# A change to a kernel

A Trainium2 kernel in raw Bass. Each change is traced through the code before it is run; then its result is given, and at the end why.

## The inputs

From the reference program:

~~~python
kernel_name = 'mk_lm_tower_d1_tok_ids512_r4_312ec1'
~~~

The reference program's inputs, by name, type and shape:

~~~text
x: int32 [128, 128]
L0_tok_pos_table: float32 [512, 128]
L0_tok_nest_table: float32 [16, 128]
L0_tok_seg_table: float32 [8, 128]
L0_tok_W: float32 [384, 128]
L0_attn_wq: float32 [128, 8, 64]
L0_attn_bq: float32 [8, 64]
L0_attn_wk: float32 [128, 8, 64]
L0_attn_bk: float32 [8, 64]
L0_attn_wv: float32 [128, 8, 64]
L0_attn_bv: float32 [8, 64]
L0_attn_wo: float32 [8, 64, 128]
L0_attn_bo: float32 [128]
L0_ffn_router_w: float32 [8, 128]
L0_ffn_router_b: float32 [8]
L0_ffn_fc1_w: float32 [8, 512, 128]
L0_ffn_fc1_b: float32 [8, 512]
L0_ffn_fc2_w: float32 [8, 128, 256]
L0_ffn_fc2_b: float32 [8, 128]
~~~

## The kernel

This version passes the check below. Parts that the changes do not touch are left out, as marked.

~~~python
import numpy as np
import concourse.bass as bass
from concourse import mybir
from concourse.alu_op_type import AluOpType as ALU
from contextlib import ExitStack
S = 128
D = 128
HEADS, HD = 8, 64
PAIRS = HEADS // 2
NEST, SEG = 16, 8
PARTS = 3
CODES = PARTS * (NEST + SEG)
EXPERTS, HID = 8, 256
D2 = D + EXPERTS
FC1 = 2 * HID
GB = 4
OB = 2 * GB
BLK = 256
# ... lines 19 to 23 left out
W1ROW = 2 * FC1 + 4
TOPK = 2
LISTS = TOPK * EXPERTS
XBUFS = 8
WBUFS = 4
# ... lines 29 to 31 left out
LEAD = 64
SW_LEAD = 16
PER_SEQUENCE = ("project", "probsT", "mix", "scale1")
def octet_steps(octets_done):
    steps = []
# ... lines 37 to 39 left out
    for k in range(OB):
# ... lines 41 to 81 left out
        elif n == 3:
            steps.append(("residual", half + 1))
        if octets_done == 0:
            steps.extend(("pad", n) for n in ((2 * k, 2 * k + 1) if k < GB else (GB + k,)))
            steps.append(("w1_hi", k))
        if octets_done == 1:
            steps.append(("w1_lo", k))
        steps.append(("exp", k, 1))
    return steps
def last_steps():
    steps = []
    for t in (1, 2):
        for st in octet_steps(3):
            turn = OB if st[0] in PER_SEQUENCE else 2
            if st[1] + (t - 1) * turn < 0:
# ... lines 97 to 108 stand in the diff
    ACT = mybir.ActivationFunctionType
    AX = mybir.AxisListType.X
    groups = nseq // GB
    octets = nseq // OB
    U32 = mybir.dt.uint32
    NT = nseq * S
    PH = NT // BLK + EXPERTS
    R = NT + BLK
    PR = EXPERTS * (R + BLK)
    TRASH = LISTS + EXPERTS
    ctx = ExitStack()
    with ctx:
        def sb(name, shape, dt=F32):
            return ctx.enter_context(nc.sbuf_tensor(name, shape, dt))
        def sem(name):
            return ctx.enter_context(nc.semaphore(name))
        led = []
        def led_sem(name):
            s = sem(name)
            led.append(s)
            return s
        ident = sb("ident", [128, 128])
        causal = sb("causal", [128, 128])
        part_code = sb("part_code", [CODES, 1])
        part_mask = sb("part_mask", [CODES, PARTS])
        small = sb("small", [CODES, 4])
# ... lines 135 to 137 left out
        code_table = sb("code_table", [CODES, D2], BF16)
        w_hi = sb("w_hi", [128, 3, HEADS * HD], F32R)
        w_lo = sb("w_lo", [128, 3, HEADS * HD], F32R)
# ... lines 141 to 147 left out
        onehot = sb("onehot", [CODES, GB * S], BF16)
        h = [sb(f"h{i}", [S, GB, D2]) for i in range(2)]
        stats = sb("stats", [S, GB, 6]); moments = sb("moments", [S, GB, 2])
        var_eps = sb("var_eps", [S, GB]); rstd = sb("rstd", [S, GB]); minus_half = sb("minus_half", [S, GB])
        normed = sb("normed", [S, GB, D])
        xT_hi = [sb(f"xT_hi{i}", [D, GB * S], F32R) for i in range(2)]
        xT_lo = [sb(f"xT_lo{i}", [D, GB * S], F32R) for i in range(2)]
# ... lines 155 to 167 left out
        codes_sb = scratch(0, nseq, 2 * S, BF16).rearrange("p (a s) -> p a s", a=2)
        t_full, t_rest, t_rest2, t_acc = [scratch(0, CODES, D2) for _ in range(4)]
        t_hi, t_mid, t_lo = [scratch(0, CODES, D2, BF16) for _ in range(3)]
        w_raw = qT[0][:, 0:3]
        centre = scratch(1, 128, 128); w_embT = scratch(1, 128, 3 * D); w_oT = scratch(1, 128, HEADS * HD)
        bias_oT = scratch(1, 128, 1); bias_oTs = scratch(1, 128, S)
# ... lines 174 to 181 left out
        residual = [sb(f"residual{i}", [S, GB, D2]) for i in range(2)]
# ... lines 183 to 202 left out
        w1_parts = sb("w1_parts", [D, EXPERTS, W1ROW], F32R)
        w2 = sb("w2", [128, EXPERTS * 2 * D])
        b2_all = sb("b2_all", [S, EXPERTS * D])
        b2_now = [sb(f"b2_now{i}", [S, D]) for i in range(XBUFS)]
        table_in = sb("table_in", [S, 1])
        zeros = sb("zeros", [S, D])
        w1_now = [sb(f"w1_now{i}", [D, W1ROW], F32R) for i in range(WBUFS)]
        b1_now = [w1_now[i][:, 2 * FC1:W1ROW].bitcast(F32) for i in range(WBUFS)]
# ... lines 211 to 215 left out
        x3_hi = [xT_hi[0][:, 0:BLK], xT_hi[1][:, 0:BLK]]; x3_lo = [xT_lo[0][:, 0:BLK], xT_lo[1][:, 0:BLK]]
        gate = [masked[1][:, 4 * i:4 * i + 4].rearrange("p (a b) s -> p a (b s)", a=2) for i in range(2)]
        actT = [probsT[:, 4 * i:4 * i + 4].rearrange("p (a b) s -> p a (b s)", a=2) for i in range(2)]
        ps = ctx.enter_context(nc.psum_tensor("ps", [128, 8, 512], F32))
# ... lines 220 to 226 stand in the diff
        xhi_ready = led_sem("xhi_ready"); xlo_ready = led_sem("xlo_ready")
        qk_full = led_sem("qk_full"); qk_ready = led_sem("qk_ready"); v_full = led_sem("v_full"); v_ready = led_sem("v_ready")
# ... lines 229 to 238 left out
        p_own = sem("p_own")
# ... lines 240 to 249 left out
        scattered = [[sem(f"scattered{par}_{k}") for k in range(TOPK)] for par in range(2)]
# ... lines 251 to 257 left out
        added = [sem(f"added{i}") for i in range(XBUFS)]
        silu_in = led_sem("silu_in")
        s_w1 = sem("s_w1"); s_w2 = sem("s_w2"); s_b1 = sem("s_b1"); s_w1hi = sem("s_w1hi"); s_w1lo = sem("s_w1lo"); s_wrT = sem("s_wrT"); b2_ready = led_sem("b2_ready"); based = led_sem("based")
# ... lines 261 to 266 stand in the diff
        @block.sync
        def _(sp):
            sp.dma_start(x_raw[:], a["x"]).then_inc(s_x, 16)
# ... lines 270 to 280 stand in the diff
            sp.dma_start(bias_qk[:, 1], a["bk"]).then_inc(s_wqkv, 16)
# ... lines 282 to 292 stand in the diff
                sp.dma_start(code_rows[par][PARTS * NEST:CODES], codes_dram[1:2, bass.ds(G * GB * S, GB * S)].broadcast_to([PARTS * SEG, GB * S])).then_inc(codes_in[par], 16)
            def pad_pair(n):
# ... lines 295 to 306 left out
            def octet(o, steps):
                for st in steps:
# ... lines 309 to 328 left out
            def load_rows(k, i, j):
                sp.wait_ge(added[j], SW_LEAD + 32 * i)
                carry_wait(sp)
                first = sp.value_load(table[0:1, bass.ds(XBUFS * i + j, 1)], min_val=0, max_val=PR - BLK)
# ... lines 333 to 339 stand in the diff
                octet(o, octet_steps(2))
            octet(octets - 1, last_steps())
# ... lines 342 to 355 left out
        def _(pool):
            own = [0]
            def link(ins):
                own[0] += 1
                ins.then_inc(p_own, 1)
                pool.wait_ge(p_own, own[0])
            pool.iota(small[:, 0:1], pattern=[[0, 1]], base=0, channel_multiplier=1,
                      allow_small_or_imprecise_dtypes=True).then_inc(s_const, 1)
# ... lines 364 to 366 left out
            pool.tensor_scalar(centre[:], ident[:], -1.0 / D, None, ALU.add).then_inc(s_centre, 1)
# ... lines 368 to 390 left out
            def step(o, st):
                kind, i = st[0], st[1]
                if kind == "rstd":
# ... lines 394 to 397 left out
                    pool.tensor_scalar(var_eps[:], moments[:, :, 1], EPS, None, ALU.add).then_inc(var_ready, 1)
                    pool.wait_ge(var_ready, LEAD + G + 1)
                    pool.tensor_tensor(rstd[:], var_eps[:], minus_half[:], ALU.pow).then_inc(rstd_ready, 1)
                elif kind == "route_rstd":
# ... lines 402 to 405 left out
                    pool.tensor_scalar(var_eps2[:], moments2[:, :, 1], EPS, None, ALU.add).then_inc(var2_ready, 1)
                    pool.wait_ge(var2_ready, LEAD + G + 1)
                    pool.tensor_tensor(rstd2[:], var_eps2[:], minus_half[:], ALU.pow).then_inc(rstd2_ready, 1)
                elif kind == "route_scale":
# ... lines 410 to 414 left out
                    pool.tensor_scalar(normed2[i % 2][:, :, TOKEN:TOKEN + 1].bitcast(I32), normed2[1 - i % 2][:, :, TOKEN:TOKEN + 1].bitcast(I32),
                                       float(GB * S), None, ALU.add).then_inc(token_ready, 1)
# ... lines 417 to 424 left out
                elif kind == "scale0":
                    b, par = OB * o + i, i % 2
                    pool.wait_ge(inv0_ready, LEAD + b + 1)
                    carry_wait(pool)
                    pool.tensor_tensor(probs[par][:, 0:4], probs[par][:, 0:4], inv_sums[par][:, 0:4].unsqueeze(2).broadcast_to([S, 4, S]),
                                       ALU.mult).then_inc(scaled0, 1)
                elif kind == "w1_lo":
# ... lines 432 to 437 stand in the diff
                    pool.wait_ge(embedded_r, LEAD + G + 1)
                    pool.wait_ge(h2_ready, LEAD + GB * (G - 1))
                    pool.tensor_tensor(residual[i % 2][:], h[i % 2][:], bias_o[:].unsqueeze(1).broadcast_to([S, GB, D2]),
                                       ALU.add).then_inc(residual_ready, 1)
                elif kind == "route_ranks":
# ... lines 443 to 446 left out
                    for j in range(GB):
                        pool.tensor_tensor(filled[:, j + 1], filled[:, j], ranks[:, 1, :, j], ALU.add).then_inc(filled_step, 1)
                        pool.wait_ge(filled_step, LEAD + GB * G + j + 1)
                    pool.tensor_tensor(rows_f[:], ranks[:, 0], filled[:, 0:GB].rearrange("p j k e -> p k j e"), ALU.add).then_inc(rows_c, 1)
# ... lines 451 to 453 left out
                    pool.tensor_tensor(rows_2[:], rows_f[:], chosen[:], ALU.mult).then_inc(rows_a, 1)
# ... lines 455 to 472 left out
            for st in first_steps():
                if st[0] == "residual":
                    pool.wait_ge(s_bias_o, 1)
# ... lines 476 to 479 left out
            with pool.Fori(2, octets) as o:
                for st in octet_steps(2):
                    step(o, st)
            steps = last_steps()
            n = steps.index(("route_ranks", 1)) + 1
            for st in steps[:n]:
                step(octets - 1, st)
            pool.wait_ge(filled_next, LEAD + 2 * octets)
            pool.tensor_copy(ends[:], filled[0:1, 0].rearrange("p k e -> p (k e)")).then_inc(ends_ready, 1)
            for st in steps[n:]:
                step(octets - 1, st)
# ... lines 491 to 498 left out
                                                    y[j][:, r, 0:(PART, D)[k]], None).then_inc(added[j], 16)
        @block.scalar
# ... lines 501 to 507 stand in the diff
            nc.scalar.copy(w_o[:, :, D:D2], ps[:, KEY, 4 * EXPERTS:8 * EXPERTS].rearrange("p (c e) -> p c e", c=PAIRS)).then_inc(s_ext, 1)
# ... lines 509 to 518 stand in the diff
                act.wait_ge(h2_full, LEAD + n - 1)
                nc.scalar.copy(x3_hi[z], ps[:, XB[z], 0:BLK]).then_inc(x3hi_ready, 1)
            def weights(n, j, e):
                act.wait_ge(actT_ready, LEAD + 2 * (n - WBUFS + 1))
                carry_wait(act)
                act.dma_start(w1_now[j % WBUFS][:].bitcast(F32), w1_parts[:, bass.ds(e, 1)].bitcast(F32).rearrange("p a c -> p (a c)")).then_inc(w1_in[j % WBUFS], 16)
                act.wait_ge(y_ready, LEAD + n - XBUFS + 1)
                nc.scalar.copy(b2_now[j][:], b2_all[:, bass.ds(e * D, D)]).then_inc(b2_ready, 1)
            def block_of(n, j, experts, last=False, ahead=True):
# ... lines 528 to 530 left out
                for f in range(2):
                    nc.scalar.activation(gate[z][:, f], ps[:, H1[z], f * BLK:(f + 1) * BLK], ACT.Silu,
                                         bias=b1_now[j % WBUFS][:, f:f + 1]).then_inc(gate_ready, 1)
                if ahead:
# ... lines 535 to 548 stand in the diff
                    act.wait_ge(qk_full, LEAD + 2 * PAIRS * G + n + 1)
                    if n == 0:
                        act.wait_ge(scores_full, LEAD + GB * (G - 1))
                    if kind == "query":
                        nc.scalar.activation(qT[par][:, pair], ps[:, QUERY], ACT.Identity, bias=bias_q8[:, pair:pair + 1],
                                             scale=HD ** -0.5).then_inc(qk_ready, 1)
                    else:
                        nc.scalar.activation(kT[par][:, pair], ps[:, KEY], ACT.Identity, bias=bias_qk[:, 1, pair:pair + 1],
                                             scale=1.0).then_inc(qk_ready, 1)
                elif kind == "value":
# ... lines 559 to 561 left out
                    nc.scalar.copy(v[par][:, j], ps[:, VALUE]).then_inc(v_ready, 1)
                elif kind == "exp":
                    b, par, half = OB * o + i, i % 2, st[2]
# ... lines 565 to 567 left out
                    for n in range(half * PAIRS, (half + 1) * PAIRS):
                        ins = nc.scalar.activation(probs[par][:, n], masked[par][:, n], ACT.Exp, bias=neg_max[par][:, n:n + 1],
                                                   scale=1.0, accum_out=sums[par][:, n:n + 1])
                    ins.then_inc(probs_ready if half else exp0_ready, 1)
                elif kind == "probsT":
                    b = OB * o + i
                    act.wait_ge(pTa_full, LEAD + b + 1)
                    act.wait_ge(mix_full, LEAD + b)
                    nc.scalar.copy(probsT[:, 0:4], ps[:, PROBST]).then_inc(pTa_ready, 1)
# ... lines 577 to 581 left out
                elif kind == "w1_hi":
                    act.wait_ge(s_w1, 16)
                    nc.scalar.copy(w1_parts[:, i, 0:FC1], w1_parts[:, i, FC1:2 * FC1].bitcast(F32)).then_inc(s_w1hi, 1)
                elif kind == "mix":
                    b = OB * o + i
# ... lines 587 to 594 stand in the diff
            with act.Fori(2, octets) as o:
                for st in octet_steps(2):
                    step(o, st)
            for st in last_steps():
                step(octets - 1, st)
            nc.scalar.activation(table_in[:], zeros[:, 0:1], ACT.Silu).then_inc(silu_in, 1)
# ... lines 601 to 603 left out
            carry_wait(act)
            for n in range(EXPERTS // 2, EXPERTS):
# ... lines 606 to 612 stand in the diff
                weights(j, j, act.value_load(table_e[0:1, j:j + 1], min_val=0, max_val=EXPERTS - 1))
            act.wait_ge(packs_ready, LEAD + 1)
# ... lines 615 to 629 left out
        def _(dve):
            own = [0]
            def link(ins):
                own[0] += 1
# ... lines 634 to 654 stand in the diff
            link(V.tensor_scalar(gt[:], xf[:], 39990.0, None, ALU.is_gt))
            link(V.tensor_scalar(up[:], xf[:], 40.0, None, ALU.is_equal))
            link(V.tensor_scalar(down[:], xf[:], 41.0, None, ALU.is_equal))
            for o_, c_ in ((123.0, 125.0), (91.0, 93.0)):
                link(V.scalar_tensor_tensor(up[:], xf[:], o_, up[:], ALU.is_equal, ALU.add))
                link(V.scalar_tensor_tensor(down[:], xf[:], c_, down[:], ALU.is_equal, ALU.add))
            link(V.tensor_tensor(up[:], up[:], down[:], ALU.subtract))
            link(V.memset(xf[:], 0.0))
            link(V.tensor_tensor_scan(down[:], up[:], xf[:], 0.0, ALU.add, ALU.add))
            link(V.tensor_tensor_scan(up[:], gt[:], xf[:], 0.0, ALU.add, ALU.add))
            link(V.tensor_copy(seg_int[:], up[:]))
            link(V.tensor_tensor_scan(gt[:], down[:], down[:], 0.0, ALU.min, ALU.min))
            link(V.tensor_tensor(down[:], down[:], gt[:], ALU.subtract))
# ... lines 668 to 673 stand in the diff
            link(V.tensor_copy(t_hi[:], t_full[:]))
            link(V.tensor_tensor(t_rest[:], t_full[:], t_hi[:], ALU.subtract))
            link(V.tensor_copy(t_mid[:], t_rest[:]))
            link(V.tensor_tensor(t_rest2[:], t_rest[:], t_mid[:], ALU.subtract))
            link(V.tensor_copy(t_lo[:], t_rest2[:]))
# ... lines 679 to 691 stand in the diff
                    dve.wait_ge(codes_in[par], LEAD + 16 * (G - par + 2))
                    dve.wait_ge(embed_r_full, LEAD + G)
                    V.tensor_scalar(onehot[:], code_rows[par][:], part_code[:], None, ALU.is_equal).then_inc(onehot_ready, 1)
# ... lines 695 to 705 stand in the diff
                    dve.wait_ge(normed_ready, LEAD + G)
                    for j in range(GB):
                        ins = V.bn_stats(stats[:, j], h[par][:, j, 0:D])
# ... lines 709 to 711 left out
                    for j in range(GB):
                        ins = V.bn_aggr(moments[:, j], stats[:, j])
                    ins.then_inc(moments_ready, 1)
                elif kind == "norm":
                    dve.wait_ge(rstd_ready, LEAD + G + 1)
                    dve.wait_ge(normT_full, LEAD + G)
                    for j in range(GB):
# ... lines 719 to 733 stand in the diff
                    V.tensor_tensor(masked[par][:], ps[:, SCORES:SCORES + 2].rearrange("p a (n k) -> p (a n) k", n=4),
                                    causal[:].unsqueeze(1).broadcast_to([S, HEADS, S]), ALU.min).then_inc(masked_ready, 1)
# ... lines 736 to 738 left out
                elif kind == "probsT":
                    dve.wait_ge(pTb_full, LEAD + b + 1)
                    dve.wait_ge(mix_full, LEAD + b)
                    V.tensor_copy(probsT[:, 4:8], ps[:, PROBST + 1].rearrange("p (n k) -> p n k", n=4)).then_inc(pTb_ready, 1)
# ... lines 743 to 746 left out
                elif kind == "scale1":
# ... lines 748 to 750 left out
                    V.tensor_tensor(probs[par][:, 4:8], probs[par][:, 4:8], inv_sums[par][:, 4:8].unsqueeze(2).broadcast_to([S, 4, S]),
                                    ALU.mult).then_inc(scaled1, 1)
                elif kind == "project":
# ... lines 754 to 760 left out
                    V.tensor_tensor(h2[hp][:, j], ps[:, QUERY, 0:D2], residual[hp][:, j], ALU.add).then_inc(h2_ready, 1)
# ... lines 762 to 773 left out
                elif kind == "route_scale":
# ... lines 775 to 777 left out
                    V.tensor_tensor(raw[:], h2[par][:, :, D:D2], rstd2[:].unsqueeze(2).broadcast_to([S, GB, EXPERTS]), ALU.mult).then_inc(raw_ready, 1)
# ... lines 779 to 784 left out
                    V.tensor_tensor(logits[:], raw[:],
                                    bias_r[:].unsqueeze(1).broadcast_to([S, GB, EXPERTS]), ALU.add).then_inc(logits_ready, 1)
# ... lines 787 to 799 left out
                elif kind == "route_choose":
                    dve.wait_ge(gap_exp_ready, LEAD + G)
                    V.tensor_tensor(gap[:], top[:, :, 1], top[:, :, 0], ALU.subtract).then_inc(gap_ready, 1)
# ... lines 803 to 808 left out
                    for k in range(2):
                        V.tensor_tensor(chosen[:, k], expert_no[:].unsqueeze(1).broadcast_to([S, GB, EXPERTS]),
                                        top_no[:, :, k:k + 1].broadcast_to([S, GB, EXPERTS]), ALU.is_equal).then_inc(chosen_ready, 1)
                elif kind == "route_weight":
                    dve.wait_ge(gap_exp_ready, LEAD + G + 1)
                    V.tensor_scalar(gap_one[:], gap_exp[:], 1.0, None, ALU.add).then_inc(gap_one_ready, 1)
# ... lines 815 to 817 left out
                    V.tensor_tensor(normed2[par][:, :, WEIGHT[1]], gap_exp[:], normed2[par][:, :, WEIGHT[0]], ALU.mult).then_inc(weight1_ready, 1)
                elif kind == "route_ranks":
                    dve.wait_ge(ranks_full, LEAD + G + 1)
                    dve.wait_ge(rows_c, LEAD + G)
                    V.tensor_copy(ranks[:], ps[:, VALUE, 0:2 * TOPK * GB * EXPERTS].rearrange("p (a k j e) -> p a k j e", a=2, k=TOPK, j=GB)).then_inc(ranks_ready, 1)
                elif kind == "route_rows":
                    dve.wait_ge(rows_a, LEAD + G + 1)
                    dve.wait_ge(row_ready, LEAD + G)
                    V.tensor_reduce(row_f[:], rows_2[:], AX, ALU.add).then_inc(rows_b, 1)
# ... lines 827 to 831 left out
                    V.tensor_scalar(normed2[par][:, :, TARGET:ROW].bitcast(I32), row_f[:, 1].unsqueeze(2), 2.0, 1.0,
                                    ALU.mult, ALU.add).then_inc(row_ready, 1)
# ... lines 834 to 847 left out
            def make_table(k):
# ... lines 849 to 859 left out
                V.tensor_scalar(table[:, k * PH:(k + 1) * PH], tab_b[:, k], float(BLK), None, ALU.mult).then_inc(table_ready, 1)
# ... lines 861 to 865 left out
            def rest(n, z):
                dve.wait_ge(x3hi_ready, LEAD + n + 1)
                V.tensor_tensor(x3_lo[z], ps[:, XB[z], 0:BLK], x3_hi[z].bitcast(F32), ALU.subtract).then_inc(x3lo_ready, 1)
            def give(k, i, j):
# ... lines 870 to 872 left out
                for r in range(2):
                    ins = V.scalar_tensor_tensor(y[j][:, r, 0:D], ps[:, YB[j % 2], r * D:(r + 1) * D], xt[j][:, r, WEIGHT[k]:WEIGHT[k] + 1],
                                                 xt[j][:, r, BASE:BASE + D], ALU.mult, ALU.add)
                ins.then_inc(y_ready, 1)
            def base(k, i, j):
                dve.wait_ge(xt_in[j], LEAD + 16 * (i + 1))
                dve.wait_ge(b2_ready, LEAD + XBUFS * i + j + 1)
                for r in range(2):
                    ins = V.scalar_tensor_tensor(xt[j][:, r, BASE:BASE + D], b2_now[j][:], xt[j][:, r, WEIGHT[k]:WEIGHT[k] + 1],
                                                 xt[j][:, r, BASE:BASE + D], ALU.mult, ALU.add)
                ins.then_inc(based, 1)
            def block_of(n, j):
# ... lines 885 to 887 left out
                for f in range(2):
                    dve.wait_ge(gate_ready, LEAD + 2 * n + f + 1)
# ... lines 890 to 897 stand in the diff
            with dve.Fori(2, octets) as o:
                for st in octet_steps(2):
                    step(o, st)
            for st in last_steps():
                step(octets - 1, st)
# ... lines 903 to 905 left out
            def turn(k, i, before, first=False, last=False):
                for j in range(XBUFS):
# ... lines 908 to 912 left out
                    elif not first:
# ... lines 914 to 916 left out
                    if first and k == 0 and j == 2:
                        make_table(1)
            for k in range(TOPK):
                for n in range(2):
                    rest(k * PH + n, n)
                turn(k, k * turns, None, first=True)
# ... lines 923 to 927 left out
        def _(pe):
            T = nc.tensor
# ... lines 930 to 936 stand in the diff
            for c in range(3):
                T.matmul(ps[:, KEY, (1 + c) * EXPERTS:(2 + c) * EXPERTS], w_embT[:, c * 128:(c + 1) * 128], w_c[:], start=True, stop=True)
            for c in range(PAIRS):
                ins = T.matmul(ps[:, KEY, (4 + c) * EXPERTS:(5 + c) * EXPERTS], w_oT[:, c * 128:(c + 1) * 128], w_c[:], start=True, stop=True)
            ins.then_inc(s_ext_ps, 1)
            pe.wait_ge(s_w, 16 * 4)
            pe.wait_ge(s_ext, 1)
            T.matmul(ps[:, VALUE, 0:D2], posT[:], w_emb[:, 0], start=True, stop=True, skip_group_check=True)
            T.matmul(ps[0:CODES, VALUE, D2:2 * D2], nestT[:], w_emb[:, 1], start=False, stop=False, skip_group_check=True)
            T.matmul(ps[0:CODES, VALUE, D2:2 * D2], segT[:], w_emb[:, 2], start=False, stop=True, skip_group_check=True).then_inc(s_table_ps, 1)
            pe.wait_ge(s_bias_v, 1)
            pe.wait_ge(s_ext, 2)
            pe.wait_ge(s_wc, 2)
            for n in range(PAIRS):
                T.matmul(ps[:, MIX, 0:D2], bias_v[:, n], w_o[:, n], start=(n == 0), stop=False)
            T.matmul(ps[:, MIX, D:D2], bias_oTs[:], w_c[:], start=False, stop=True).then_inc(s_bias_o_ps, 1)
            pe.wait_ge(s_table, 1)
            pe.wait_ge(s_pool, 1)
            def three(dst, w_hi_, w_lo_, x_hi_, x_lo_):
# ... lines 956 to 997 stand in the diff
                elif kind == "key":
                    pair = st[2]
                    pe.wait_ge(qk_ready, LEAD + 2 * PAIRS * G + 2 * pair)
                    cols = slice(pair * 128, (pair + 1) * 128)
                    three(ps[:, KEY], w_hi[:, 1, cols], w_lo[:, 1, cols], xT_hi[par][:], xT_lo[par][:]).then_inc(qk_full, 1)
                elif kind == "value":
                    j = st[2]
# ... lines 1005 to 1010 stand in the diff
                        pe.wait_ge(embedded_r, LEAD + G + 2)
                    else:
                        pe.wait_ge(xlo_ready, LEAD + G + 2)
                    cols = slice(j * S, (j + 1) * S)
                    three(ps[:, VALUE], xT_hi[par][:, cols], xT_lo[par][:, cols], w_hi[:, 2], w_lo[:, 2]).then_inc(v_full, 1)
                elif kind == "scores":
# ... lines 1017 to 1021 left out
                    for pair in range(PAIRS):
                        for e in range(2):
                            rows = slice(e * HD, (e + 1) * HD)
                            ins = T.matmul(ps[:, SCORES + e, pair * S:(pair + 1) * S], qT[gp][rows, pair, cols],
# ... lines 1026 to 1075 left out
            def fc1(i, j, side):
                z, bank, full = j % 2, (H1, H2)[side], (h1_full, h2_full)[side]
# ... lines 1078 to 1083 left out
            def fc2(n, j, e):
# ... lines 1085 to 1087 left out
                for r in range(2):
                    for half in range(2):
                        ins = T.matmul(ps[:, YB[z], r * D:(r + 1) * D], actT[z][:, half, r * S:(r + 1) * S],
                                       w2[:, bass.ds(e * 2 * D + half * D, D)], start=(half == 0), stop=(half == 1))
                ins.then_inc(fc2_full, 1)
            def block_of(i, j, first=False, last=False):
# ... lines 1094 to 1098 left out
                if not first:
# ... lines 1100 to 1102 left out
                if not first:
                    fc2(n - 1, (j - 1) % XBUFS, e)
                if not last:
                    rows_in(n + 2, i + (j + 2) // XBUFS, (j + 2) % XBUFS)
# ... lines 1107 to 1113 stand in the diff
            with pe.Fori(2, octets) as o:
                for st in octet_steps(2):
                    step(o, st)
            for st in last_steps():
                step(octets - 1, st)
            pe.wait_ge(ranks_ready, LEAD + 2 * octets)
            turns = PH // XBUFS
            for k in range(TOPK):
# ... lines 1122 to 1124 left out
                for j in range(XBUFS):
                    block_of(k * turns, j, first=(j == 0))
# ... lines 1127 to 1134 left out
def kernel(**i):
# ... lines 1136 to 1139 left out
    nseq = i["x"].shape[0]
# ... lines 1141 to 1168 left out
~~~

## The check

Each version is built for the chip and then run in the instruction-level simulator with its race detector on. The run must end, and the outputs must be finite and agree with the reference within bounds. A version can fail by a data race, a semaphore race, a deadlock, NaN or inf, wrong values, a read of memory that it has not written, or a refusal by the build. The simulator fills memory that was never written with NaN and refuses most reads of bytes that still belong to an earlier tile.

## Change 1, to the kernel above

~~~diff
--- before.py
+++ after.py
@@ -97,12 +97,11 @@
                 steps.append((st[0], st[1] + t * turn, *st[2:]))
     return steps
 def first_steps():
-    steps = [(w, 0) for w in ("onehot", "embed", "embed_r", "stats", "rstd")] + [("split", 0), ("onehot", 1)]
-    steps += [(w, 0) for w in ("norm", "normT", "xlo")] + [("bias", 0)]
-    between = {0: [("embed", 1)], 1: [("embed_r", 1)], 2: [("normT", 1)], 3: []}
-    behind = {0: [("stats", 1), ("rstd", 1)], 1: [("norm", 1)], 2: [("xlo", 1)], 3: [("onehot", 2), ("residual", 0)]}
+    steps = [("split", 0)] + [(w, 0) for w in ("onehot", "embed", "embed_r", "stats", "rstd")] + [("onehot", 1)]
+    steps += [("norm", 0), ("normT", 0), ("embed", 1), ("embed_r", 1), ("xlo", 0), ("bias", 0)]
+    behind = ((("stats", 1), ("rstd", 1)), (("norm", 1), ("normT", 1)), (("xlo", 1),), (("onehot", 2), ("residual", 0)))
     for n in range(PAIRS):
-        steps += [(w, 0, n) for w in ("query", "value", "key")] + between[n] + behind[n]
+        steps += [(w, 0, n) for w in ("query", "value", "key")] + [*behind[n]]
     return steps
 def build(nc, a, out, codes_dram, xs, pads, spare, nseq):
     F32, F32R, BF16, I32 = mybir.dt.float32, mybir.dt.float32r, mybir.dt.bfloat16, mybir.dt.int32
@@ -220,7 +219,7 @@
         SCORES, PROBST, MIX, QUERY, KEY, VALUE = 0, 2, 4, 5, 6, 7
         s_const = sem("s_const"); s_x = sem("s_x"); s_w = sem("s_w"); s_wqkv = sem("s_wqkv"); s_codes = sem("s_codes")
         s_codes_out = sem("s_codes_out"); s_pads = sem("s_pads"); s_pads_out = sem("s_pads_out"); s_pool = sem("s_pool"); s_dve = sem("s_dve"); s_table_ps = sem("s_table_ps")
-        s_table = sem("s_table"); s_whi = sem("s_whi"); s_wlo = sem("s_wlo"); s_bias_v = sem("s_bias_v"); s_wr = sem("s_wr"); s_centre = sem("s_centre"); s_wc_ps = sem("s_wc_ps"); s_wc = sem("s_wc"); s_ext_ps = sem("s_ext_ps"); s_ext = sem("s_ext"); s_bias_o_ps = sem("s_bias_o_ps"); s_bias_o = sem("s_bias_o")
+        s_table = sem("s_table"); s_whi = sem("s_whi"); s_wlo = sem("s_wlo"); s_bias_v = sem("s_bias_v"); s_wr = sem("s_wr"); s_bo = sem("s_bo"); s_br = sem("s_br"); s_codes_more = sem("s_codes_more"); act_in = sem("act_in"); s_centre = sem("s_centre"); s_wc_ps = sem("s_wc_ps"); s_wc = sem("s_wc"); s_ext_ps = sem("s_ext_ps"); s_ext = sem("s_ext"); s_bias_o_ps = sem("s_bias_o_ps"); s_bias_o = sem("s_bias_o")
         codes_in = [led_sem("codes_in0"), led_sem("codes_in1")]
         onehot_ready = led_sem("onehot_ready"); embed_full = led_sem("embed_full"); embedded = led_sem("embedded")
         moments_ready = led_sem("moments_ready"); normed_ready = led_sem("normed_ready"); normT_full = led_sem("normT_full")
@@ -261,6 +260,10 @@
         s_zero = sem("s_zero"); wait_carried = sem("wait_carried"); s_trash = sem("s_trash")
         block = ctx.enter_context(nc.Block())
         xs_parts = xs[1].rearrange("n (a c) -> (n a) c", a=2)
+        def bank_of(kind, G, opening):
+            if not opening:
+                return VALUE
+            return {"embed": (SCORES, PROBST), "embed_r": (SCORES + 1, PROBST + 1), "normT": (VALUE, MIX)}[kind][G]
         def carry_wait(eng):
             eng.sem_inc(wait_carried, 1)
         XB, H1, H2, YB = [0, 7], [1, 3], [2, 4], [5, 6]
@@ -270,11 +273,11 @@
             sp.dma_start(w_router[:], a["wr"]).then_inc(s_wr, 16)
             sp.dma_start(w_embT[:], a["w_embT"]).then_inc(s_wrT, 16)
             sp.dma_start(w_oT[:], a["woT"]).then_inc(s_wrT, 16)
-            sp.dma_start(bias_oT[:], a["boT"]).then_inc(s_wr, 16)
             sp.dma_start(posT[:], a["posT"]).then_inc(s_w, 16)
             sp.dma_start(w_emb[:, :, 0:D], a["w_emb"].rearrange("(c p) n -> p c n", c=3)).then_inc(s_w, 16)
             sp.dma_start(nestT[:], a["nestT"]).then_inc(s_w, 16)
             sp.dma_start(segT[:], a["segT"]).then_inc(s_w, 16)
+            sp.dma_start(bias_oT[:], a["boT"]).then_inc(s_bo, 16)
             for n, w in enumerate(("wq", "wk", "wv")):
                 sp.dma_start(w_raw[:, n], a[w]).then_inc(s_wqkv, 16)
             sp.dma_start(bias_qk[:, 0], a["bq"]).then_inc(s_wqkv, 16)
@@ -282,11 +285,11 @@
             sp.dma_start(bias_vT[:], a["bv"]).then_inc(s_wqkv, 16)
             sp.dma_start(bias_o[:, 0:D], a["bo"].broadcast_to([128, D])).then_inc(s_wqkv, 16)
             sp.dma_start(w_o[:, :, 0:D], a["wo"].rearrange("(c p) n -> p c n", c=PAIRS)).then_inc(s_wqkv, 16)
+            sp.dma_start(bias_r[:], a["br"].broadcast_to([S, EXPERTS])).then_inc(s_br, 16)
             sp.wait_ge(s_codes, 2)
             cd = codes_dram.rearrange("k (b s) -> b k s", s=S)
             sp.dma_start(cd[0:nseq], codes_sb[:]).then_inc(s_codes_out, 16)
-            sp.dma_start(cd[nseq:nseq + 2 * OB], codes_sb[0:2 * OB]).then_inc(s_codes_out, 16)
-            sp.wait_ge(s_codes_out, 32)
+            sp.wait_ge(s_codes_out, 16)
             def load_codes(G, par):
                 sp.wait_ge(onehot_ready, LEAD + G - 1)
                 sp.dma_start(code_rows[par][0:PARTS * NEST], codes_dram[0:1, bass.ds(G * GB * S, GB * S)].broadcast_to([PARTS * NEST, GB * S])).then_inc(codes_in[par], 16)
@@ -333,7 +336,13 @@
                 sp.dma_start(xt[j], xs[k][bass.ds(first, BLK)].rearrange("(p r) c -> p r c", r=2)).then_inc(xt_in[j], 16)
             load_codes(0, 0)
             load_codes(1, 1)
+            sp.dma_start(cd[nseq:nseq + 2 * OB], codes_sb[0:2 * OB]).then_inc(s_codes_more, 16)
             load_codes(2, 0)
+            sp.dma_start(w1_parts[:, :, FC1:2 * FC1].bitcast(F32), a["w1"].rearrange("p (e c) -> p e c", e=EXPERTS)).then_inc(s_w1, 16)
+            sp.dma_start(w1_parts[:, :, 2 * FC1:W1ROW].bitcast(F32), a["b1"].rearrange("p (e c) -> p e c", e=EXPERTS)).then_inc(s_b1, 16)
+            sp.dma_start(w2[:], a["w2"]).then_inc(s_w2, 16)
+            sp.dma_start(b2_all[:], a["b2"].broadcast_to([S, EXPERTS * D])).then_inc(s_w2, 16)
+            sp.wait_ge(s_codes_more, 16)
             for o in range(2):
                 octet(o, octet_steps(o))
             with sp.Fori(2, octets) as o:
@@ -432,6 +441,9 @@
                     pool.wait_ge(s_w1hi, i + 1)
                     pool.tensor_tensor(w1_parts[:, i, FC1:2 * FC1], w1_parts[:, i, FC1:2 * FC1].bitcast(F32),
                                        w1_parts[:, i, 0:FC1].bitcast(F32), ALU.subtract).then_inc(s_w1lo, 1)
+                elif kind == "split":
+                    pool.wait_ge(s_whi, 2)
+                    pool.tensor_tensor(w_lo[:], w_raw[:], w_hi[:].bitcast(F32), ALU.subtract).then_inc(s_wlo, 1)
                 elif kind == "residual":
                     G = 2 * o + i
                     pool.wait_ge(embedded, LEAD + G + 1)
@@ -501,7 +513,10 @@
         def _(act):
             for s in led[0::2]:
                 act.sem_inc(s, LEAD)
-            act.dma_start(w1_parts[:, :, FC1:2 * FC1].bitcast(F32), a["w1"].rearrange("p (e c) -> p e c", e=EXPERTS)).then_inc(s_w1, 16)
+            act.wait_ge(s_const, 1)
+            nc.scalar.copy(table_in[0:CODES], small[:, 0:1]).then_inc(act_in, 1)
+            act.wait_ge(s_wc_ps, 1)
+            nc.scalar.copy(w_c[:], ps[:, KEY, 0:EXPERTS]).then_inc(s_wc, 1)
             act.wait_ge(s_ext_ps, 1)
             act.wait_ge(s_w, 16 * 4)
             nc.scalar.copy(w_emb[:, :, D:D2], ps[:, KEY, EXPERTS:4 * EXPERTS].rearrange("p (c e) -> p c e", c=3)).then_inc(s_ext, 1)
@@ -509,10 +524,6 @@
             act.wait_ge(s_wqkv, 16 * 8)
             nc.scalar.mul(bias_q8[:], bias_qk[:, 0], HD ** -0.5).then_inc(s_whi, 1)
             nc.scalar.copy(w_hi[:], w_raw[:]).then_inc(s_whi, 1)
-            act.dma_start(w1_parts[:, :, 2 * FC1:W1ROW].bitcast(F32), a["b1"].rearrange("p (e c) -> p e c", e=EXPERTS)).then_inc(s_b1, 16)
-            act.dma_start(bias_r[:], a["br"].broadcast_to([S, EXPERTS])).then_inc(s_w2, 16)
-            act.dma_start(w2[:], a["w2"]).then_inc(s_w2, 16)
-            act.dma_start(b2_all[:], a["b2"].broadcast_to([S, EXPERTS * D])).then_inc(s_w2, 16)
             act.wait_ge(s_zero, 1)
             def halve(n, z):
                 act.wait_ge(x3T_full, LEAD + n + 1)
@@ -535,14 +546,14 @@
                     weights(n + WBUFS - 1, (j + WBUFS - 1) % XBUFS, (experts >> (3 * j)) & (EXPERTS - 1))
                 if not last:
                     halve(n + 2, z)
-            def step(o, st):
+            def step(o, st, opening=False):
                 kind, i = st[0], st[1]
                 if kind == "normT":
                     G, par = 2 * o + i, i % 2
                     act.wait_ge(normT_full, LEAD + G + 1)
                     act.wait_ge(v_full, LEAD + GB * (G - 1))
                     act.wait_ge(qk_full, LEAD + 2 * PAIRS * (G - 1))
-                    nc.scalar.copy(xT_hi[par][:], ps[:, VALUE]).then_inc(xhi_ready, 1)
+                    nc.scalar.copy(xT_hi[par][:], ps[:, bank_of("normT", G, opening)]).then_inc(xhi_ready, 1)
                 elif kind in ("query", "key"):
                     G, par, pair = 2 * o + i, i % 2, st[2]
                     n = 2 * pair + (kind == "key")
@@ -587,8 +598,9 @@
                     act.wait_ge(mix_full, LEAD + b + 1)
                     act.wait_ge(project_full, LEAD + b)
                     nc.scalar.copy(mixedT[:], ps[:, MIX]).then_inc(mixT_ready, 1)
+            act.wait_ge(s_codes_more, 16)
             for st in first_steps():
-                step(0, st)
+                step(0, st, opening=True)
             for o in range(2):
                 for st in octet_steps(o):
                     step(o, st)
@@ -606,7 +618,7 @@
                 end = act.value_load(ends[0:1, n:n + 1], min_val=0, max_val=PR - BLK)
                 act.dma_start(xs[0][bass.ds(end, BLK)], pads[n]).then_inc(padded, 16)
             act.wait_ge(s_b1, 16)
-            act.wait_ge(s_w2, 16 * 3)
+            act.wait_ge(s_w2, 16 * 2)
             act.wait_ge(s_w1lo, EXPERTS)
             act.wait_ge(table_ready, LEAD + 1)
             for j in range(WBUFS - 1):
@@ -634,21 +646,6 @@
                 ins.then_inc(s_dve, 1)
                 dve.wait_ge(s_dve, own[0])
             V = nc.vector
-            dve.wait_ge(s_const, 1)
-            p = small[:, 0:1]
-            acc, cmp_ = small[:, 1:2], small[:, 2:3]
-            n3 = PARTS * NEST
-            link(V.tensor_copy(part_code[:], p))
-            link(V.memset(acc, 0.0))
-            for edge, code_step, part_step in ((NEST, -NEST, 1), (2 * NEST, -NEST, 1), (n3, -NEST, -2),
-                                               (n3 + SEG, -SEG, 1), (n3 + 2 * SEG, -SEG, 1)):
-                link(V.tensor_scalar(cmp_, p, float(edge), None, ALU.is_ge))
-                link(V.scalar_tensor_tensor(part_code[:], cmp_, float(code_step), part_code[:], ALU.mult, ALU.add))
-                link(V.scalar_tensor_tensor(acc, cmp_, float(part_step), acc, ALU.mult, ALU.add))
-            for n in range(PARTS):
-                link(V.tensor_scalar(part_mask[:, n:n + 1], acc, float(n), None, ALU.is_equal))
-            dve.wait_ge(s_wc_ps, 1)
-            V.tensor_copy(w_c[:], ps[:, KEY, 0:EXPERTS]).then_inc(s_wc, 1)
             dve.wait_ge(s_x, 16)
             xf, up, down, gt = scan
             link(V.tensor_copy(xf[:], x_raw[:]))
@@ -668,6 +665,19 @@
             V.tensor_scalar(codes_sb[:, 0], down[:], 0.0, float(NEST - 1), ALU.max, ALU.min).then_inc(s_codes, 1)
             link(V.tensor_scalar(seg_int[:], seg_int[:], SEG - 1, None, ALU.bitwise_and))
             V.tensor_copy(codes_sb[:, 1], seg_int[:]).then_inc(s_codes, 1)
+            dve.wait_ge(s_const, 1)
+            p = small[:, 0:1]
+            acc, cmp_ = small[:, 1:2], small[:, 2:3]
+            n3 = PARTS * NEST
+            link(V.tensor_copy(part_code[:], p))
+            link(V.memset(acc, 0.0))
+            for edge, code_step, part_step in ((NEST, -NEST, 1), (2 * NEST, -NEST, 1), (n3, -NEST, -2),
+                                               (n3 + SEG, -SEG, 1), (n3 + 2 * SEG, -SEG, 1)):
+                link(V.tensor_scalar(cmp_, p, float(edge), None, ALU.is_ge))
+                link(V.scalar_tensor_tensor(part_code[:], cmp_, float(code_step), part_code[:], ALU.mult, ALU.add))
+                link(V.scalar_tensor_tensor(acc, cmp_, float(part_step), acc, ALU.mult, ALU.add))
+            for n in range(PARTS):
+                link(V.tensor_scalar(part_mask[:, n:n + 1], acc, float(n), None, ALU.is_equal))
             dve.wait_ge(s_table_ps, 1)
             link(V.tensor_copy(pos_emb[:], ps[:, VALUE, 0:D2]))
             link(V.tensor_copy(t_full[:], ps[0:CODES, VALUE, D2:2 * D2]))
@@ -679,13 +689,13 @@
             link(V.tensor_scalar(t_acc[:], t_hi[:], part_mask[:, 0:1], None, ALU.mult))
             link(V.scalar_tensor_tensor(t_acc[:], t_mid[:], part_mask[:, 1:2], t_acc[:], ALU.mult, ALU.add))
             V.scalar_tensor_tensor(code_table[:], t_lo[:], part_mask[:, 2:3], t_acc[:], ALU.mult, ALU.add).then_inc(s_table, 1)
-            dve.wait_ge(s_wr, 32)
+            dve.wait_ge(s_bo, 16)
             V.tensor_copy(bias_oTs[:], bias_oT[:].broadcast_to([128, S])).then_inc(s_wc, 1)
             dve.wait_ge(s_wqkv, 16 * 8)
             V.tensor_copy(bias_v[:], bias_vT[:].unsqueeze(2).broadcast_to([128, PAIRS, S])).then_inc(s_bias_v, 1)
             dve.wait_ge(s_table, 1)
             dve.wait_ge(s_pool, 1)
-            def step(o, st):
+            def step(o, st, opening=False):
                 kind, i = st[0], st[1]
                 G, b, par = 2 * o + i, OB * o + i, i % 2
                 if kind == "onehot":
@@ -695,11 +705,11 @@
                 elif kind == "embed":
                     dve.wait_ge(embed_full, LEAD + G + 1)
                     dve.wait_ge(residual_ready, LEAD + G - 1)
-                    V.tensor_tensor(h[par][:, :, 0:D], ps[:, VALUE].rearrange("p (j d) -> p j d", j=GB),
+                    V.tensor_tensor(h[par][:, :, 0:D], ps[:, bank_of(kind, G, opening)].rearrange("p (j d) -> p j d", j=GB),
                                     pos_emb[:, 0:D].unsqueeze(1).broadcast_to([S, GB, D]), ALU.add).then_inc(embedded, 1)
                 elif kind == "embed_r":
                     dve.wait_ge(embed_r_full, LEAD + G + 1)
-                    V.tensor_tensor(h[par][:, :, D:D2], ps[:, VALUE, 0:GB * EXPERTS].rearrange("p (j e) -> p j e", j=GB),
+                    V.tensor_tensor(h[par][:, :, D:D2], ps[:, bank_of(kind, G, opening), 0:GB * EXPERTS].rearrange("p (j e) -> p j e", j=GB),
                                     pos_emb[:, D:D2].unsqueeze(1).broadcast_to([S, GB, EXPERTS]), ALU.add).then_inc(embedded_r, 1)
                 elif kind == "stats":
                     dve.wait_ge(embedded, LEAD + G + 1)
@@ -719,15 +729,12 @@
                         ins = V.tensor_scalar(normed[:, j], h[par][:, j, 0:D], moments[:, j, 0:1], rstd[:, j:j + 1],
                                               ALU.subtract, ALU.mult)
                     ins.then_inc(normed_ready, 1)
-                elif kind == "split":
-                    dve.wait_ge(s_whi, 2)
-                    V.tensor_tensor(w_lo[:], w_raw[:], w_hi[:].bitcast(F32), ALU.subtract).then_inc(s_wlo, 1)
                 elif kind == "bias":
                     dve.wait_ge(s_bias_o_ps, 1)
                     V.tensor_tensor(bias_o[:], ps[:, MIX, 0:D2], bias_o[:], ALU.add).then_inc(s_bias_o, 1)
                 elif kind == "xlo":
                     dve.wait_ge(xhi_ready, LEAD + G + 1)
-                    V.tensor_tensor(xT_lo[par][:], ps[:, VALUE], xT_hi[par][:].bitcast(F32), ALU.subtract).then_inc(xlo_ready, 1)
+                    V.tensor_tensor(xT_lo[par][:], ps[:, bank_of("normT", G, opening)], xT_hi[par][:].bitcast(F32), ALU.subtract).then_inc(xlo_ready, 1)
                 elif kind == "scores":
                     dve.wait_ge(scores_full, LEAD + b + 1)
                     dve.wait_ge(probs_ready, LEAD + b - 1)
@@ -890,8 +897,8 @@
                     V.scalar_tensor_tensor(actT[z][:, f], ps[:, H2[z], f * BLK:(f + 1) * BLK], b1_now[j % WBUFS][:, 2 + f:3 + f], gate[z][:, f],
                                            ALU.add, ALU.mult).then_inc(actT_ready, 1)
             for st in first_steps():
-                step(0, st)
-            dve.wait_ge(s_w2, 16 * 3)
+                step(0, st, opening=True)
+            dve.wait_ge(s_br, 16)
             for o in range(2):
                 for st in octet_steps(o):
                     step(o, st)
@@ -930,7 +937,7 @@
             for s in led[1::2]:
                 pe.sem_inc(s, LEAD)
             pe.wait_ge(s_centre, 1)
-            pe.wait_ge(s_wr, 32)
+            pe.wait_ge(s_wr, 16)
             T.matmul(ps[:, KEY, 0:EXPERTS], centre[:], w_router[:], start=True, stop=True).then_inc(s_wc_ps, 1)
             pe.wait_ge(s_wc, 1)
             pe.wait_ge(s_wrT, 32)
@@ -956,42 +963,43 @@
                 T.matmul(dst, w_hi_, x_hi_, start=True, stop=False)
                 T.matmul(dst, w_hi_, x_lo_, start=False, stop=False)
                 return T.matmul(dst, w_lo_, x_hi_, start=False, stop=True)
-            def step(o, st, first=False):
+            def step(o, st, opening=False):
                 kind, i = st[0], st[1]
                 G, b, par = 2 * o + i, OB * o + i, i % 2
                 if kind == "embed":
-                    if first:
-                        pe.wait_ge(xlo_ready, LEAD + G)
-                    else:
+                    bank = bank_of(kind, G, opening)
+                    if not opening:
                         pe.wait_ge(v_ready, LEAD + GB * (G - 1) + 1)
                     pe.wait_ge(onehot_ready, LEAD + G + 1)
                     for j in range(GB):
-                        ins = T.matmul(ps[:, VALUE, j * D:(j + 1) * D], onehot[:, j * S:(j + 1) * S], code_table[:, 0:D],
+                        ins = T.matmul(ps[:, bank, j * D:(j + 1) * D], onehot[:, j * S:(j + 1) * S], code_table[:, 0:D],
                                        start=True, stop=True)
                     ins.then_inc(embed_full, 1)
                 elif kind == "embed_r":
-                    if first:
-                        pe.wait_ge(embedded, LEAD + G + 1)
-                    else:
+                    bank = bank_of(kind, G, opening)
+                    if not opening:
                         pe.wait_ge(v_ready, LEAD + GB * (G - 1) + 2)
                     for j in range(GB):
-                        ins = T.matmul(ps[:, VALUE, j * EXPERTS:(j + 1) * EXPERTS], onehot[:, j * S:(j + 1) * S], code_table[:, D:D2],
+                        ins = T.matmul(ps[:, bank, j * EXPERTS:(j + 1) * EXPERTS], onehot[:, j * S:(j + 1) * S], code_table[:, D:D2],
                                        start=True, stop=True)
                     ins.then_inc(embed_r_full, 1)
                 elif kind == "normT":
-                    if not first:
+                    bank = bank_of(kind, G, opening)
+                    if not opening:
                         pe.wait_ge(v_ready, LEAD + GB * (G - 1) + 3)
+                    elif G == 1:
+                        pe.wait_ge(s_bias_o, 1)
                     pe.wait_ge(embedded_r, LEAD + G + 1)
                     pe.wait_ge(normed_ready, LEAD + G + 1)
                     for j in range(GB):
-                        ins = T.transpose(ps[:, VALUE, j * S:(j + 1) * S], normed[:, j], ident[:])
+                        ins = T.transpose(ps[:, bank, j * S:(j + 1) * S], normed[:, j], ident[:])
                     ins.then_inc(normT_full, 1)
                 elif kind == "query":
                     pair = st[2]
                     if pair == 0:
                         pe.wait_ge(xlo_ready, LEAD + G + 1)
                     pe.wait_ge(qk_ready, LEAD + 2 * PAIRS * G + 2 * pair - 1)
-                    if not first:
+                    if not opening:
                         pe.wait_ge(h2_ready, LEAD + GB * (G - 1) + pair - 2)
                     cols = slice(pair * 128, (pair + 1) * 128)
                     three(ps[:, QUERY], w_hi[:, 0, cols], w_lo[:, 0, cols], xT_hi[par][:], xT_lo[par][:]).then_inc(qk_full, 1)
@@ -1005,6 +1013,8 @@
                     pe.wait_ge(v_ready, LEAD + GB * G + j)
                     if j == 0:
                         pe.wait_ge(ranks_ready, LEAD + G - 3)
+                    elif opening:
+                        pass
                     elif j == 1:
                         pe.wait_ge(embedded, LEAD + G + 2)
                     elif j == 2:
@@ -1107,7 +1117,7 @@
             for st in first_steps():
                 if st == ("query", 0, 0):
                     pe.wait_ge(s_wlo, 1)
-                step(0, st, first=(st[1] == 0))
+                step(0, st, opening=True)
             for o in range(2):
                 for st in octet_steps(o):
                     step(o, st)
~~~

### Trace

1. Hunks in order.
 - `first_steps`: `split` goes first, `embed 1` and `embed_r 1` follow `normT 0`, `normT 1` follows pair 1, `xlo 1` follows pair 2.
 - New semaphores `s_bo`, `s_br`, `s_codes_more`, `act_in`; new `bank_of` (banks 0/2, 1/3, 7/4).
 - SP: `bias_oT` on `s_bo`; `bias_r` on `s_br`; second codes store on `s_codes_more`; the w1, b1, w2 and b2 loads move here; wait on `s_codes_out` falls to 16.
 - Pool takes `split`.
 - ACT: loads removed, `table_in` copy and `w_c` copy added, `s_codes_more` wait added, `s_w2` wait is 32.
 - DVE: part_code block moved after the scan, `w_c` copy and `split` removed, waits changed, banks by `bank_of`.
 - PE: `s_wr` wait is 16, opening waits removed, `s_bias_o` wait added.

2. `s_wr`, `s_bo`, `s_br`, `s_w2` counts. `s_wr` keeps only `w_router`, 16, and PE waits for 16. `bias_oT` gives `s_bo` 16 and DVE waits for it before `bias_oTs`. `bias_r` gives `s_br` 16, waited before the octets that use it in `logits`. `s_w2` has two DMAs, 32; ACT waits for `16 * 2`. Each wait equals the total of its semaphore, so no partial count can satisfy it.

3. Can `pe.wait_ge(s_wc, 1)` be met by the wrong increment? ACT adds one after `w_c`, DVE adds one after `bias_oTs`, now on different engines. DVE reaches `bias_oTs` only after `dve.wait_ge(s_table_ps, 1)`, whose increment PE issues after passing `s_wc` 1. The DVE increment is therefore always second, and the first is ACT's copy. `s_wc` 2 then covers both.

4. KEY bank in the setup. PE writes columns 0:8, increments `s_wc_ps`; ACT reads; PE writes columns 8 onward after `s_wc` 1. ACT's `s_ext` copies follow `s_ext_ps`. No two engines are in bank 6 together. ACT's `table_in[0:CODES]` copy is [72, 1] on both sides; its source is the iota output, guarded by `s_const` 1. The tile is written again by ACT only at the tail, on a strict FIFO engine with hundreds of handshakes between. `act_in` has no waiter, which harms nothing.

5. `part_code` and `part_mask` are now built after the scan. Readers: `t_acc` and `code_table` (after `s_table_ps`) and `onehot`, all later on DVE, and every write is linked. The column `small[:, 0:1]` is only read by both engines; `acc` and `cmp_` are other columns.

6. `split` on Pool. It waits `s_whi` 2, which ACT reaches after `s_wqkv` 128, so `w_raw` and `w_hi` are complete. Operands are three SBUF tensors of [128, 3, 512], the F32R output has the same form as Pool's `w1_lo`. `w_raw` lies in `qT[0]`: is it overwritten early? ACT writes `qT[0]` after `qk_full`, and PE waits `s_wlo` 1 before `("query", 0, 0)`. Does Pool stall anyone by waiting first? ACT needs `s_const`, `s_wc_ps`, `s_ext_ps` and `s_w`; those come from Pool's earlier setup, PE and loads. No cycle in the printed lines.

7. Codes. SP waits `s_codes` 2, stores `cd[0:nseq]`, waits 16. `load_codes(0, 0)` and `(1, 1)` need `onehot_ready` 63 and 64, supplied by the LEAD increments. The store of rows nseq onward is issued next, without waiting for any ACT step, so ACT's `s_codes_more` wait cannot lock. `load_codes(2, 0)` reads sequences 8 to 11, outside the new store for `nseq` of several octets, and waits for 65, after `onehot 0` read `code_rows[0]`. SP waits `s_codes_more` before any octet can read the tail rows.

8. Can `codes_sb` be overwritten while that store reads it? The definition of `scratch` is left out, placed with the attention buffers. qT, kT and v are written by ACT, which has waited 16. `masked` is written by DVE after `scores_full`, which needs ACT's `qk_ready`. Either host is covered; `t_full` and its kin are other scratch pieces, though their layout is not printed.

9. PE opening run. `embed 0`: onehot 65, bank 0. `embed_r 0`: bank 1. `normT 0`: `embedded_r` 65, `normed_ready` 65, bank 7. Bank 7's table sums were read by DVE before `s_table`, which PE waited for. `embed 1`: onehot 66, bank 2; DVE wrote onehot 1 after `embed_r_full` 65. `embed_r 1`: bank 3. `query 0`: `xlo_ready` 65, so both readers of bank 7 are done (xlo itself waited for xhi). `value 0` then writes bank 7 safely; values 1 to 3 wait `v_ready` 65, 66, 67, and no embed of group 1 uses the bank, so the `pass` drops nothing needed.

10. `normT 1` in MIX. The bank holds the bias sum read by DVE's `bias`; PE waits `s_bias_o` 1. DVE reaches `bias` after `xlo 0`, which needs ACT's copy of `normT 0`. DVE `norm 1` waits `rstd_ready` 66 and `normT_full` 65, so `normed` is free. ACT copies bank 4 to `xT_hi[1]`, then DVE `xlo 1` reads the same bank after `xhi_ready` 66. No deadlock: stats 1, rstd 1, norm 1 need no query of group 0.

11. Do the attention steps overwrite banks 0 to 4 too early? Banks 0 and 2 were read by `embed`, and stats waits `embedded` 65 and 66 before `normed_ready`, which PE took. Banks 1 and 3: PE waited `embedded_r` 65 and 66 in the normT steps. Bank 4: PE's first mix needs `pTb_ready`, a DVE instruction later than `xlo 1` in the strict FIFO. Query (1, 0) also waits `xlo_ready` 66. The full order of octet steps is partly left out, but the DVE order closes bank 4.

12. Steady state after the opening. `bank_of` returns VALUE. `embed 2` waits `v_ready` 69, value (1, 0) copied; value (1, 1) waits `embedded` 67. Counts match, since each opening step still increments once. `onehot 2` waits `embed_r_full` 66 and is given by `embed_r 1`.

13. Moved w1, b1, w2, b2 loads. ACT `w1_hi` waits `s_w1` 16; Pool follows by `s_w1hi`. The b1 columns are disjoint from FC1 and covered by `s_b1`. PE reads `w2` only after ACT's waits feed `w1_in`. SP issues them after onehot 65, which does not depend on them.

14. Weighing. No fault survives on the printed lines. The riskiest new access is `normT 1` in MIX, closed by `pe.wait_ge(s_bias_o, 1)` and the DVE order after `xlo 1`; next is the `s_wc` pair, closed by `s_table_ps`. Remaining doubt lies in left-out lines: the scratch layout, the total of semaphores, and unseen waits on changed counts. The forecast is that the version passes.

Verdict before the run: it passes the check (chance of passing: 80 in 100).

### Result

The version passed the check. It also gave the right result on a Trainium2 chip.

## Why change 1 passed

A near version failed with a data race:

~~~text
RaceCondition: Single-core race (core 0)
WRITE(v0) without proper synchronization with prior op READ(v0) that updates s_codes_more to 16, but this WRITE only waited on s_codes_more >= 0. The prior op is SDMA packets on HWDGE queue of SP (qSPDynamicHW) engines 0,1,2,3,4,5,6,7,8,9,10,11,12,13,14,15 (#23 on engine 0).
Prior Instruction I-79 :  SP DMACopy out=[dt.bfloat16@codes_set+16384:[[128, 16], [18432, 2], [1, 128]]] in=[dt.bfloat16@v0_set+1536:[[4096, 16], [128, 2], [1, 128]]] queue=qSPDynamicHW mode=Copy oob_is_err=True cce_op=AluOpType.bypass single_packet=False ant_dge_precooked=True  update:S[s_codes_more]+=16
[cut]
~~~

From that version to this one:

~~~diff
--- before.py
+++ after.py
@@ -599,4 +599,5 @@
                     act.wait_ge(project_full, LEAD + b)
                     nc.scalar.copy(mixedT[:], ps[:, MIX]).then_inc(mixT_ready, 1)
+            act.wait_ge(s_codes_more, 16)
             for st in first_steps():
                 step(0, st, opening=True)
~~~

The weak spot is the second store of codes, `cd[nseq:nseq + 2 * OB]`. Its source `codes_sb` is scratch memory, and the near version's message places it in the `v0` set. ACT later overwrites `v[0]` with `nc.scalar.copy(v[par][:, j], ps[:, VALUE])` in the opening steps.

In the earlier kernel SP ran `sp.wait_ge(s_codes_out, 32)` before `load_codes`. The chain `codes_in`, one-hot, embedding and value then carried both stores' completion to ACT. The change waits only for 16, and the second store signals `s_codes_more`. SP waits on that after issuing `load_codes(2, 0)`, but SP's own wait orders nothing on ACT.

The near version lacked `act.wait_ge(s_codes_more, 16)`. Its message reports that a WRITE of `v0` waited only on `s_codes_more >= 0` after the READ by SP DMACopy I-79. The writer is cut off; likely it is ACT's value copy. The added line is the only difference and stands before `first_steps()` on ACT, so every ACT write of `v[0]` follows the full 16. The Trainium skill's DMA page states the rule: only the full 16 means that the transfer is done.

The line cannot lock: SP issues the store after `s_codes` 2, `s_codes_out` 16 and two `load_codes`, whose waits of 63 and 64 are met by the LEAD increments.

The trace in hindsight. The forecast was right. Step 8 decided it: it asked whether `codes_sb` could be overwritten during the store and closed it with ACT's wait. The scratch layout was left out of the kernel; the near message settles that the host is `v0`. Step 14 nevertheless ranked `normT 1` in MIX as riskiest. Step 11's claim that the first mix needs `pTb_ready`, and step 13's claim about how PE comes to read `w2`, rest on left-out lines. The pass in the simulator supports both orders, and the build settles the doubt over the total of semaphores.

To carry over. When a completion wait on a DMA is moved or split so that later work can start sooner, find every engine that later writes the DMA's source bytes, scratch aliases included, and check that each one is still ordered behind the DMA, as here by a wait, directly or through a chain, for that DMA's full 16.
